# A change to a kernel

A Trainium2 kernel in Tile for eight cores. Each change is traced through the code before it is run; then its result is given, and at the end why.

## The inputs

From the reference program:

~~~python
kernel_name = 'mk_adaln_d1_jaxref_r4_60af2d'
~~~

The reference program's inputs, by name, type and shape, before any split over the cores:

~~~text
L0_attn_x: bfloat16 [4, 2048, 256]
L0_attn_Wq: bfloat16 [256, 256]
L0_attn_Wk: bfloat16 [256, 256]
L0_attn_Wv: bfloat16 [256, 256]
L0_attn_Wo: bfloat16 [256, 256]
L0_attn_bo: bfloat16 [256]
L0_attn_proj: bfloat16 [16, 64, 16]
L0_ffn_router_prob: bfloat16 [4, 512, 4]
L0_ffn_norm_w: bfloat16 [256]
L0_ffn_norm_b: bfloat16 [256]
L0_ffn_q_w: bfloat16 [256, 256]
L0_ffn_q_b: bfloat16 [256]
L0_ffn_k_w: bfloat16 [256, 256]
L0_ffn_k_b: bfloat16 [256]
L0_ffn_v_w: bfloat16 [256, 256]
L0_ffn_v_b: bfloat16 [256]
L0_ffn_o_w: bfloat16 [256, 256]
L0_ffn_o_b: bfloat16 [256]
L0_c: bfloat16 [4, 256]
L0_wmod: bfloat16 [256, 1536]
~~~

## The kernel

This version passes the check below. Parts that the changes do not touch are left out, as marked.

~~~python
import numpy as np
import ml_dtypes
import concourse.bass as bass
from concourse import mybir
from concourse.libnrt import (
    TRN2_NUM_CORES_PER_NODE,
    PhysicalAddress,
    get_dma_mask_from_physical,
    logical_to_physical_core_id,
)
BF = mybir.dt.bfloat16
F32 = mybir.dt.float32
ALU = mybir.AluOpType
ACTF = mybir.ActivationFunctionType
# ... lines 15 to 20 left out
EPS_LN = 1e-5
QBLOCKS = [(0, 512), (512, 256), (768, 128), (896, 128)]
# ... lines 23 to 27 left out
def _const_bf16():
    ident = np.eye(128, dtype=np.float32)
# ... lines 30 to 41 left out
    return np.concatenate([ident, ind, ind8, m2], axis=1).astype(ml_dtypes.bfloat16)
# ... lines 43 to 61 left out
def _engines(src, dst, count):
    free = get_dma_mask_from_physical(src, dst)
    mine = [e for e in range(16) if free >> e & 1][:count]
    return sum(1 << e for e in mine), len(mine)
def kernel(tc, ins, outs):
# ... lines 67 to 71 left out
    IN = {k.replace("L0_", ""): v for k, v in ins.items()}
    NB = len(QBLOCKS)
    with (
        tc.sbuf_pool(name="sb", bufs=1) as sb,
        tc.sbuf_pool(name="wk", bufs=2) as wk,
        tc.psum_pool(name="ps", bufs=2) as ps,
    ):
        KVloc = sb.tile([128, 8, 33], F32, name="KVloc")
        KVrem = sb.tile([128, 8, 33], F32, name="KVrem")
        KL = [sb.tile([128, 4, 512], BF, name=f"KL{g}") for g in range(2)]
        KR = [sb.tile([128, 4, 512], BF, name=f"KR{g}") for g in range(2)]
        VL = [sb.tile([128, 4, 8, 64], BF, name=f"VL{g}") for g in range(2)]
        VR = [sb.tile([128, 4, 8, 64], BF, name=f"VR{g}") for g in range(2)]
        OUTS = [sb.tile([128, n // 128, 256], BF, name=f"OUT{j}") for j, (_, n) in enumerate(QBLOCKS)]
        OREC = [nc.dram_tensor(f"orec{j}", [8, n // 128, 128, 256], BF) for j, (_, n) in enumerate(QBLOCKS)]
# ... lines 87 to 97 stand in the diff
                return ps.tile([128, 512], F32, tag="mm", name=name)
            def mmb(name="mmb"):
                return ps.tile([128, 512], BF, tag="mm", name=name)
            def acc(name="acc"):
                return ps.tile([128, 512], F32, tag="acc", name=name)
            ones_b = sb.tile([128, 128], BF, name="ones_b")
            nc.vector.memset(ones_b[:], 1.0)
            def keep_warm(n, src=None, dst=None):
                if dst is None:
                    dst = acc("warm")[:]
                for _ in range(n):
                    nc.tensor.matmul(dst, ones_b[:], WU if src is None else src, start=True, stop=True)
# ... lines 110 to 112 left out
            CBI = sb.tile([128, 128], BF, name="CBI")
            CB = sb.tile([128, 1066], BF, name="CB")
            CF = sb.tile([128, 527], F32, name="CF")
            WN = {}
            def load_w(eng, key):
                t = sb.tile([128, 2, 256], BF, name="wn_" + key)
                eng.dma_start(out=t[:], in_=IN[key].rearrange("(c p) d -> p c d", p=128))
                WN[key] = t
# ... lines 121 to 140 left out
            nc.sync.dma_start(out=CF[:], in_=cf_t[bass.ds(pid, 1), :, :].rearrange("o p f -> (o p) f"))
            BO = sb.tile([128, 256], BF, name="BO")
            OB = sb.tile([128, 256], BF, name="OB")
            nc.sync.dma_start(out=BO[:], in_=IN["attn_bo"][:].unsqueeze(0).to_broadcast([128, 256]))
# ... lines 145 to 148 left out
            for key in ("ffn_k_w", "ffn_q_w", "ffn_v_w", "ffn_o_w"):
                load_w(nc.sync, key)
            nc.sync.dma_start(out=OB[:], in_=IN["ffn_o_b"][:].unsqueeze(0).to_broadcast([128, 256]))
            QBb = sb.tile([128, 4], BF, name="QBb")
            VBb = sb.tile([128, 4], BF, name="VBb")
            nc.gpsimd.memset(VBb[:], 0.0)
            qbv = IN["ffn_q_b"].rearrange("(r a d) -> a d r", a=2, d=32)
            vbv = IN["ffn_v_b"].rearrange("(r a d) -> a d r", a=2, d=32)
            for a in range(2):
                for du in range(2):
                    nc.sync.dma_start(out=QBb[a * 64 + du * 32:a * 64 + du * 32 + 32, :], in_=qbv[a])
                nc.sync.dma_start(out=VBb[a * 64:a * 64 + 32, :], in_=vbv[a])
            ident = CBI[:]
# ... lines 162 to 164 left out
            qlim = CF[:, 13:14]
            coef = CF[:, 14:15]
# ... lines 167 to 169 left out
            nc.vector.memset(epsT[:], EPS_LN)
            ST = {}
            for nm in ("K", "Q"):
                ST[nm] = sb.tile([128, 1024], BF, name="ST" + nm)
            V1 = sb.tile([128, 8, 8, 33], BF, name="V1")
            nc.gpsimd.memset(V1[:, :, :, 32:33], 1.0)
            for g in range(2):
                nc.gpsimd.memset(VL[g][:, :, :, 32:64], 1.0)
# ... lines 178 to 189 left out
            def wtrans(key):
                tp = mmb("tr_w")
                for ic in range(2):
                    for oc in range(2):
                        nc.tensor.transpose(
                            tp[:, ic * 256 + oc * 128:ic * 256 + (oc + 1) * 128],
                            WN[key][:, oc, ic * 128:(ic + 1) * 128], ident,
                        )
                return tp
            def wcopy(key, tp, eng=None):
                t = sb.tile([128, 2, 256], BF, name="wt_" + key)
                if eng is None:
                    nc.scalar.copy(t[:].rearrange("p a b -> p (a b)"), tp[:])
                else:
# ... lines 204 to 209 stand in the diff
            mv = sb.tile([128, 8, 2], F32, name="mv")
            rs = sb.tile([128, 8], F32, name="rs")
            xh = sb.tile([128, 8, 256], BF, name="xh", tag="xh")
            hT = [sb.tile([128, 1024], BF, name=f"hT{c}") for c in range(2)]
            MC = sb.tile([128, 4], F32, name="MC")
            def stats(g):
                for t in range(4 * g, 4 * g + 4):
# ... lines 217 to 219 left out
            def xhat(g):
                for t in range(4 * g, 4 * g + 4):
                    nc.vector.tensor_scalar(
                        xh[:, t, :], X[:, t, :], mv[:, t, 0:1], rs[:, t:t + 1], ALU.subtract, ALU.mult
                    )
            def trans_h(g):
                tps = [mmb("tr_h") for c in range(2)]
                for i in range(4):
                    for c in range(2):
                        nc.tensor.transpose(
                            tps[c][:, i * 128:(i + 1) * 128], xh[:, 4 * g + i, c * 128:(c + 1) * 128], ident
                        )
                return tps
            def copy_h(g, c, tps):
                nc.scalar.activation(
                    hT[c][:, g * 512:(g + 1) * 512], tps[c][:], ACTF.Identity,
                    bias=MC[:, c:c + 1], scale=MC[:, 2 + c:3 + c],
# ... lines 237 to 245 left out
            def proj_mm(n, g):
                w = WT["attn_W" + n.lower()]
                pp = [acc("pT") for c in range(2)]
# ... lines 249 to 255 left out
            def proj_copy(n, g, pp):
                sl = slice(g * 512, (g + 1) * 512)
                for c in range(2):
                    nc.scalar.activation(FT[n][c][:, sl], pp[c][:], ACTF.Copy, scale=0.25)
                    nc.gpsimd.tensor_tensor(SQ[n][c][:, sl], FT[n][c][:, sl], FT[n][c][:, sl], ALU.mult)
            def norms(n, g):
                nn = mm("nn")
# ... lines 263 to 279 left out
            def pass1K(t):
                b = big("xw1")
# ... lines 282 to 285 left out
            def pass1Q(t):
                bs = [acc("xw1"), mm("xw1")]
# ... lines 288 to 301 left out
            def shift_a(n, g):
                sh = wk.tile([128, 4, 16], F32, name="sh")
                nc.gpsimd.tensor_tensor(
                    sh[:], MX[n][:, 4 * g:4 * g + 4, :], NN[n][:, 4 * g:4 * g + 4, :], ALU.add
# ... lines 306 to 310 left out
                nc.gpsimd.tensor_copy(out=sv[:, :, :, 0:16], in_=sh[:].unsqueeze(2).to_broadcast(bc))
                nc.gpsimd.tensor_tensor(
                    sv[:, :, :, 16:32], sh[:].unsqueeze(2).to_broadcast(bc), sv[:, :, :, 0:16], ALU.subtract
                )
            def shift_b(n, g):
                tp = mmb("tr_s")
                for i in range(4):
                    nc.tensor.transpose(tp[:, i * 128:(i + 1) * 128], SHB[n, g][:, i, :], ident)
                nc.scalar.copy(ST[n][:, g * 512:(g + 1) * 512], tp[:])
            def vproj(t2):
                p = mm("vp")
# ... lines 322 to 332 left out
            def pass2K(t):
                b = big("xw2")
# ... lines 335 to 342 left out
                EK[t] = wk.tile([128, 1024], BF, name="ek")
                nc.scalar.activation(EK[t][:], b[:], ACTF.Exp)
# ... lines 345 to 351 left out
            MR = sb.tile([128, 4, 256], F32, name="MR")
            SBr = MR[:, 1, :]
            CB1 = sb.tile([128, 256], F32, name="CB1")
            X1 = sb.tile([128, 8, 256], F32, name="X1")
            BHL = sb.tile([64, 256], BF, name="BHL")
            blo = wk.tile([128, 256], F32, name="sg", bufs=1)
            BOG = sb.tile([128, 256], F32, name="BOG")
            def modr(s):
                mr = mm("modr")
# ... lines 361 to 366 left out
            def clamp(i, name, eng):
                dst = sb.tile([128, 256], F32, name=name)
                sg = wk.tile([128, 256], F32, name="sg", bufs=1)
                ab = wk.tile([128, 256], F32, name="ab", bufs=1)
                eng.tensor_scalar(sg[:], MR[:, i, :], 0.0, 2.0, ALU.is_ge, ALU.mult)
                eng.tensor_scalar(sg[:], sg[:], -1.0, None, ALU.add)
                eng.tensor_tensor(ab[:], sg[:], MR[:, i, :], ALU.mult)
                eng.tensor_scalar(ab[:], ab[:], 0.25, None, ALU.max)
                eng.tensor_tensor(dst[:], sg[:], ab[:], ALU.mult)
                return dst
# ... lines 377 to 381 left out
            def wdup(key):
                tp = wtrans(key)
# ... lines 384 to 389 left out
            NE = 16
            def pair_send(transfers, sem):
                for arm in tc.SwitchCoreId([ET.Pool], n=4 * node):
                    lg = arm.logical
                    base = lg - lg % 8
                    me = arm.pa.phys
                    dst = _phys(base + ((lg % 8) ^ 1), arm.node_id_4)
                    mask, cnt = _engines(me, dst, NE)
                    assert cnt == NE, cnt
                    pa = PhysicalAddress.from_phys(dst)
                    for o, i in transfers:
                        cc.remote_dma(o, i, remote_sem=sem, pid=pa.pnc, routing_id=pa.rid, dma_engine_mask=mask)
# ... lines 402 to 405 left out
            nc.vector.tensor_scalar(e0[:], e0[:], 1.0, None, ALU.add)
            nc.vector.reciprocal(e0[:], e0[:])
            nc.vector.tensor_tensor(sil[:], cT[:], e0[:], ALU.mult)
# ... lines 409 to 412 left out
            mc = acc("modc")
# ... lines 414 to 420 left out
            nc.vector.tensor_scalar(MC[:, 2:4], mc[:, 2:4], 1.0, None, ALU.add)
            stats(1)
            copy_h(0, 0, th)
            tpp = ps.tile([128, 2048], BF, tag="big", name="tr_p")
            for c in range(2):
                for j in range(4):
                    nc.tensor.transpose(
                        tpp[:, c * 1024 + j * 128:c * 1024 + (j + 1) * 128], PJN[:, c, j, :], ident
# ... lines 429 to 432 left out
            rstd(rs[:, 4:8], mv[:, 4:8, 1])
# ... lines 434 to 449 left out
            for k in range(2):
                nc.gpsimd.tensor_copy(out=silb[:, k, :], in_=sil[:, k:k + 1].to_broadcast([128, 128]))
# ... lines 452 to 467 left out
            kvacc = acc("kvacc")
# ... lines 469 to 480 left out
            nc.gpsimd.tensor_scalar(CB1[:], MR[:, 2, :], 1.0, None, ALU.add)
# ... lines 482 to 495 left out
            GA = clamp(0, "GA", nc.gpsimd)
# ... lines 497 to 501 left out
            for s in range(2):
                nc.vector.tensor_tensor(NWM[:, 2 * s:2 * s + 2], NWC[:], CF[:, 2 * s:2 * s + 2], ALU.mult)
                nc.vector.tensor_tensor(NBM[:, 2 * s:2 * s + 2], NBC[:], CF[:, 2 * s:2 * s + 2], ALU.mult)
# ... lines 505 to 508 left out
            vs = mm("vs")
# ... lines 510 to 515 left out
            nc.vector.tensor_scalar(kvf, vs[:, 0:264], EPS_F, None, ALU.mult)
            kvmm(7)
            nc.vector.tensor_tensor(kvf, kvf, kvacc[:, 0:264], ALU.add)
            pair_send([(KVrem[:], KVloc[:])], s_kv)
# ... lines 520 to 522 left out
            def pass2Q(g, p2):
                sl = slice(g * 512, (g + 1) * 512)
                b = big("xwq")
                for i in range(2):
                    p = 2 * p2 + i
# ... lines 528 to 532 left out
                for i in range(2):
                    p = 2 * p2 + i
# ... lines 535 to 539 left out
                nc.scalar.activation(
                    EQ[:, 2 * p2:2 * p2 + 2, sl], b[:].rearrange("p (a b) -> p a b", a=2), ACTF.Exp
# ... lines 542 to 546 left out
            nc.vector.tensor_tensor(nw2[:], nwf[:], nwf[:], ALU.mult)
            KW2 = sb.tile([128, 2, 512], BF, name="KW2", tag="kw2")
            for ic in range(2):
                nc.vector.scalar_tensor_tensor(
                    KW2[:, ic, :], WD["ffn_k_w"][:, ic, :], nw2[:, ic:ic + 1], WD["ffn_k_w"][:, ic, :],
                    ALU.mult, ALU.mult,
# ... lines 553 to 557 left out
            nc.gpsimd.tensor_tensor(BOG[:], BO[:], GA[:], ALU.mult)
# ... lines 559 to 562 left out
            nc.gpsimd.tensor_tensor(BHL[32:33, :], blo[32:33, :], BHL[32:33, :], ALU.subtract)
            sgp = mm("sig")
# ... lines 565 to 569 left out
                    )
            for p in range(4):
                for ic in range(2):
                    nc.tensor.matmul(
                        sgp[:, 4 + p:5 + p], WD["ffn_k_w"][:, ic, p * 128:(p + 1) * 128], NBC[:, ic:ic + 1],
                        start=(ic == 0), stop=(ic == 1),
                    )
# ... lines 577 to 587 stand in the diff
            nc.vector.tensor_tensor(
                KVB[:, :, 0:32], KVloc[:, :, 0:32], M2[:, 0:32].unsqueeze(1).to_broadcast([128, 8, 32]), ALU.mult
            )
            nc.vector.tensor_tensor(
                KVB[:, :, 32:34], KVloc[:, :, 32:33].to_broadcast([128, 8, 2]),
                M2[:, 32:34].unsqueeze(1).to_broadcast([128, 8, 2]), ALU.mult,
            )
            nc.vector.tensor_scalar(
# ... lines 596 to 602 stand in the diff
            ma1 = sb.tile([128, 8, 2], F32, name="ma1")
            ra1 = sb.tile([128, 8], F32, name="ra1")
            sa2 = sb.tile([128, 8, 6], F32, name="sa2")
            ma2 = sb.tile([128, 8, 2], F32, name="ma2")
            ra2 = sb.tile([128, 8], F32, name="ra2")
            XN = [[sb.tile([128, 512], BF, name=f"XN{g}{c}") for c in range(2)] for g in range(2)]
# ... lines 609 to 614 stand in the diff
                    t, o = 4 * g + 2 * h + u, 512 * u
                    for p in range(8):
                        nc.tensor.matmul(
                            a[:, o + p * 34:o + (p + 1) * 34], EQ[:, p, t * 128:(t + 1) * 128], KVB[:, p, :],
                            start=(p == 0), stop=False, skip_group_check=True,
                        )
                    nc.tensor.matmul(
                        a[:, o:o + 272], ones_b[:], KVE[:].rearrange("p a b -> p (a b)"),
# ... lines 623 to 628 stand in the diff
                at = wk.tile([128, 2, 256], BF, name="at")
                for u in range(2):
                    nc.vector.tensor_tensor(
                        at[:, u, :].rearrange("p (r a d) -> p r a d", a=2, d=16),
                        av[:, u, :, 0:32].rearrange("p r (a d) -> p r a d", a=2),
                        dn[:, u, :, :].unsqueeze(3).to_broadcast([128, 8, 2, 16]), ALU.mult,
                    )
                AT[g, h] = at
            def wo_x(g, h):
                w = acc("wo")
                for u in range(2):
                    t, o = 4 * g + 2 * h + u, w[:, u * 256:(u + 1) * 256]
                    nc.tensor.matmul(o, ident, X[:, t, :], start=(u == 0), stop=False, skip_group_check=True)
                    nc.tensor.matmul(o, ones_b[0:64, :], BHL[:], start=False, stop=False, skip_group_check=True)
                WOS[g, h] = w
            def wo_t(g, h):
                tp = mmb("tr_a")
                for u in range(2):
                    for c in range(2):
                        nc.tensor.transpose(
                            tp[:, u * 256 + c * 128:u * 256 + (c + 1) * 128],
                            AT[g, h][:, u, c * 128:(c + 1) * 128], ident,
                        )
                aT = wk.tile([128, 2, 256], BF, name="aT")
                nc.scalar.copy(aT[:].rearrange("p a b -> p (a b)"), tp[:])
                AT[g, h] = aT
            def wo(g, h):
                for u in range(2):
                    o = WOS[g, h][:, u * 256:(u + 1) * 256]
                    for c in range(2):
                        nc.tensor.matmul(
                            o, AT[g, h][:, u, c * 128:(c + 1) * 128], WOG[:, c, :],
                            start=False, stop=(c == 1), skip_group_check=True,
                        )
            def x1copy(g, h):
                nc.scalar.copy(
                    X1[:, 4 * g + 2 * h:4 * g + 2 * h + 2, :].rearrange("p a b -> p (a b)"), WOS[g, h][:]
                )
            def x1(t):
                g, h, u = t // 4, t % 4 // 2, t % 2
                return WOS[g, h][:, u * 256:(u + 1) * 256] if g == 0 else X1[:, t, :]
            def back_a(ts):
                for t in ts:
                    nc.vector.bn_stats(sa1[:, t, :], x1(t))
                for t in ts:
# ... lines 674 to 684 stand in the diff
                for t in ts:
                    nc.vector.bn_stats(sa2[:, t, :], H2[:, t, :])
                for t in ts:
                    nc.vector.bn_aggr(ma2[:, t, :], sa2[:, t, :])
            def back_d(t, on_act=False):
                if on_act:
                    nm = wk.tile([128, 1], F32, name="nm")
                    nc.vector.scalar_tensor_tensor(
                        nm[:], ma2[:, t, 0:1], -1.0, ra2[:, t:t + 1], ALU.mult, ALU.mult
                    )
                    nc.scalar.activation(Y2[:, t, :], H2[:, t, :], ACTF.Identity, bias=nm[:], scale=ra2[:, t:t + 1])
                else:
                    nc.vector.tensor_scalar(
                        Y2[:, t, :], H2[:, t, :], ma2[:, t, 0:1], ra2[:, t:t + 1], ALU.subtract, ALU.mult
                    )
            def trans_y(g, c, on_act):
                tp = mmb("tr_y")
                for i in range(4):
                    nc.tensor.transpose(
                        tp[:, i * 128:(i + 1) * 128], Y2[:, 4 * g + i, c * 128:(c + 1) * 128], ident
                    )
                j = 2 * g + c
                if on_act:
                    nc.scalar.activation(
                        XN[g][c][:], tp[:], ACTF.Identity, bias=NBM[:, j:j + 1], scale=NWM[:, j:j + 1]
                    )
                else:
                    nc.vector.tensor_scalar(
                        XN[g][c][:], tp[:], NWM[:, j:j + 1], NBM[:, j:j + 1], ALU.mult, ALU.add
# ... lines 714 to 720 stand in the diff
                    )
                if i == 1:
                    nc.vector.tensor_scalar(QA[:, p, g * 512:(g + 1) * 512], m[:], QB[:, p:p + 1], qlim, ALU.add, ALU.max)
                elif on_act:
                    nc.scalar.activation(KL[g][:, p, :], m[:], ACTF.Identity, bias=KBI[:, p:p + 1])
                else:
                    nc.vector.tensor_scalar(KL[g][:, p, :], m[:], KBI[:, p:p + 1], None, ALU.add)
            def vv(g, i, on_act):
                m = mm("v2")
                for ic in range(2):
                    nc.tensor.matmul(
                        m[:, 0:256], XN[g][ic][:, i * 128:(i + 1) * 128], WT["ffn_v_w"][:, ic, :],
                        start=(ic == 0), stop=(ic == 1),
                    )
                src = m[:, 0:256].rearrange("p (h d) -> p h d", d=32)
                if on_act:
                    nc.scalar.copy(VL[g][:, i, :, 0:32], src)
# ... lines 738 to 876 stand in the diff
            steps = []
            def add_steps(j, p, kbs, first, last, kind):
                n = QBLOCKS[j][1]
                m = 512 // n
                for i in range(0, len(kbs), m):
                    steps.append(
# ... lines 883 to 892 left out
            for j in range(1, NB):
# ... lines 894 to 896 left out
            def emit_qk(st):
# ... lines 898 to 900 left out
                b = big("sc")
                for i, (rem, kg, kk) in enumerate(st["kbs"]):
                    Ks = (KL, KR)[rem][kg]
                    for ab in range(2):
                        rows = slice(ab * 64, ab * 64 + 64)
                        nc.tensor.matmul(
                            b[:, ab * 512 + i * n:ab * 512 + (i + 1) * n], Ks[rows, p, kk * 128:(kk + 1) * 128],
                            QA[rows, p, qs], start=True, stop=True, skip_group_check=True,
                        )
                st["b"] = b
            def emit_exp(st):
                P = wk.tile([128, 1024], BF, name="P", bufs=3)
                nc.scalar.activation(P[:], st["b"][:], ACTF.Exp, scale=0.0625)
                st["P"] = P
            def emit_pv(st):
                j, p, n = st["j"], st["p"], QBLOCKS[st["j"]][1]
                if st["start"]:
                    accs[p] = acc("pv")
                a = accs[p]
                for i, (rem, kg, kk) in enumerate(st["kbs"]):
                    Vs = (VL, VR)[rem][kg]
# ... lines 922 to 933 left out
                if st["kind"] == 1:
                    nc.vector.tensor_tensor(PART[p][:], PART[p][:], a[:], ALU.add)
                    a = PART[p]
                R = wk.tile([128, 512], F32, name="R")
                nc.vector.reciprocal(R[:, 0:n], a[:, 0:n])
                for ab in range(2):
                    o = ab * 64
                    nc.vector.tensor_tensor(
                        OT[o:o + 32, p, QBLOCKS[j][0]:QBLOCKS[j][0] + n], a[o:o + 32, 0:n], R[o + 32:o + 64, 0:n], ALU.mult
                    )
                fl = FLG[0][:, 8 * j:8 * j + 8] if j < NB - 1 else FLG[1][:]
# ... lines 945 to 948 left out
            def check_range(fl):
                m = fl.shape[-1]
                ok = wk.tile([128, m], F32, name="ok")
# ... lines 952 to 955 left out
                okm = wk.tile([128, 1], BF, name="okm")
                nc.vector.tensor_reduce(okm[:], ok[:], AX.X, ALU.min)
                cnt = mm("cnt")
                nc.tensor.matmul(cnt[0:1, 0:1], okm[:], ones_b[:, 0:1], start=True, stop=True)
                bad = wk.tile([128, 1], mybir.dt.int32, name="bad")
                nc.vector.tensor_scalar(bad[0:1, :], cnt[0:1, 0:1], 127.5, None, ALU.is_lt)
                return bad
            def redo_if(bad, blocks):
# ... lines 964 to 966 left out
                rv = nc.values_load(
                    bad[0:1, 0:1], engines=FBE, min_val=0, max_val=1,
                    skip_runtime_bounds_check_because="the value is the result of a comparison",
# ... lines 970 to 982 left out
            def true_max(q0, p, eng):
                to = acc("to")
                vd = KD[:, 2048:3072].rearrange("p (w k a d) -> p w k a d", w=4, k=4, a=2)
                eng.tensor_copy(out=KD[:, 3072:3200].unsqueeze(1), in_=QA[:, bass.ds(p, 1), bass.ds(q0, 128)])
                for u, (Ks, Vs) in enumerate(((KL, VL), (KR, VR))):
# ... lines 988 to 993 left out
                for ab in range(2):
                    rows = slice(ab * 64, ab * 64 + 32)
                    mx = wk.tile([128, 4], F32, name="mx")
                    sc = []
                    for u in range(2):
                        b = big("tsc")
                        sc.append(b)
# ... lines 1001 to 1007 left out
                    nc.vector.tensor_scalar(mx[:, 3:4], mx[:, 2:3], -0.0625, None, ALU.mult)
                    dd = wk.tile([128, 3], F32, name="dd")
                    Pt = []
                    for u in range(2):
                        P = wk.tile([128, 1024], BF, name="P", bufs=3)
                        Pt.append(P)
                        nc.scalar.activation(
                            P[:], sc[u][:], ACTF.Exp, bias=mx[:, 3:4], scale=0.0625,
                            accum_out=dd[:, u:u + 1],
                        )
                    nc.vector.tensor_tensor(dd[:, 2:3], dd[:, 0:1], dd[:, 1:2], ALU.add)
                    nc.vector.reciprocal(dd[:, 2:3], dd[:, 2:3])
                    ob = to[ab * 64:ab * 64 + 32, 0:128]
                    for u in range(2):
                        nc.vector.tensor_scalar(Pt[u][:], Pt[u][:], dd[:, 2:3], None, ALU.mult)
                        PT = wk.tile([128, 1024], BF, name="ek")
                        for kg in range(2):
                            tp = mmb("tpp")
                            for kk in range(4):
                                c0 = kg * 512 + kk * 128
                                nc.tensor.transpose(
                                    tp[:, kk * 128:(kk + 1) * 128], Pt[u][:, c0:c0 + 128], ident
                                )
                            nc.vector.tensor_copy(out=PT[:, kg * 512:(kg + 1) * 512], in_=tp[:])
# ... lines 1032 to 1038 left out
                    nc.vector.tensor_copy(
                        out=OT[ab * 64:ab * 64 + 32, bass.ds(p, 1), bass.ds(q0, 128)], in_=ob.unsqueeze(1)
                    )
            def out_rows(j):
                q0, n = QBLOCKS[j]
                g = q0 // 512
                for i in range(n // 128):
                    m = mm("op")
                    for p in range(4):
                        nc.tensor.matmul(
                            m[:, 0:256], OT[:, p, q0 + i * 128:q0 + (i + 1) * 128], OWS[g][:, p, :],
                            start=(p == 0), stop=(p == 3),
                        )
                    nc.vector.tensor_tensor(OUTS[j][:, i, :], m[:, 0:256], X1[:, q0 // 128 + i, :], ALU.add)
            def send_block(j):
                q0, n = QBLOCKS[j]
                NEO = 16
                for arm in tc.SwitchCoreId([ET.Pool], n=4 * node):
                    lg = arm.logical
                    r = lg % 8
                    dst = _phys(lg - r, arm.node_id_4)
                    if r == 0:
                        total = sum(
                            _engines(_phys(lg + s, arm.node_id_4), dst, NEO)[1] for s in range(1, 8)
                        )
                        cc.wait_inc(s_out[j], total, acquire=[OREC[j][:]])
                        continue
                    mask, cnt = _engines(arm.pa.phys, dst, NEO)
                    pa = PhysicalAddress.from_phys(dst)
                    cc.remote_dma(
                        OREC[j][r].rearrange("t p d -> p t d"), OUTS[j][:], remote_sem=s_out[j],
# ... lines 1070 to 1072 left out
                for arm in tc.SwitchCoreId([ET.SP], n=4 * node):
                    if arm.logical % 8 != 0:
                        continue
# ... lines 1076 to 1079 left out
            KD = sb.tile([128, 8192], BF, name="KD", tag="EQ")
            last = [i for i, st in enumerate(steps) if st["j"] == NB - 1]
            cut = last[6]
            bads = []
            for lo, hi in ((0, cut), (cut, len(steps))):
                for i in range(lo, lo + 2):
                    emit_qk(steps[i])
# ... lines 1087 to 1092 stand in the diff
                    if st["stop"] and st["kind"] and st["p"] == 3:
# ... lines 1094 to 1104 stand in the diff
                if lo == 0:
                    redo_if(bads[0], range(NB - 1))
                else:
                    redo_if(bads[1], [NB - 1])
                    send_block(NB - 1)
~~~

## The check

Each version is built for the chip and then run in the instruction-level simulator with its race detector on. The run must end, and the outputs must be finite and agree with the reference within bounds. A version can fail by a data race, a semaphore race, a deadlock, NaN or inf, wrong values, a read of memory that it has not written, or a refusal by the build. The simulator fills memory that was never written with NaN and refuses most reads of bytes that still belong to an earlier tile. Tile gives a tile its slot at its first write; tiles of one tag take their slots in the order in which the code first writes them, while other ready work may be reordered; a deadlock over slots is found when the kernel is built.

## Change 1, to the kernel above

~~~diff
--- before.py
+++ after.py
@@ -87,11 +87,11 @@
         coll = tc.collective(
             replica_groups=[list(range(8))],
             shared_outs=[KVrem[:]] + [t[:] for t in KR + VR + OREC],
-            sems=3 + NB,
+            sems=4 + NB,
         )
         with coll as cc:
-            s_kv, s_g0, s_g1 = cc.sems[:3]
-            s_out = cc.sems[3:]
+            s_kv, s_g0, s_g1, s_g2 = cc.sems[:4]
+            s_out = cc.sems[4:]
             def big(name="big"):
                 return ps.tile([128, 1024], F32, tag="big", name=name)
             def mm(name="mm"):
@@ -204,6 +204,9 @@
                     eng.tensor_copy(out=t[:].rearrange("p a b -> p (a b)"), in_=tp[:])
                 WT[key] = t
             def rstd(dst, var):
+                if dst.tensor is not rs[:].tensor:
+                    nc.gpsimd.tensor_scalar(dst, var, EPS_LN, -0.5, ALU.add, ALU.pow)
+                    return
                 nc.scalar.activation(dst, var, ACTF.Ln, bias=epsT[:])
                 nc.scalar.activation(dst, dst, ACTF.Exp, scale=-0.5)
             st6 = sb.tile([128, 8, 6], F32, name="st6")
@@ -577,11 +580,61 @@
             SGK = sb.tile([128, 8], F32, name="SGK")
             nc.vector.tensor_copy(out=SGK[:], in_=sgp[:, 0:8])
             KBI = sb.tile([128, 4], F32, name="KBI")
-            nc.vector.tensor_scalar(KBI[:], SGK[:, 0:4], 1e-30, None, ALU.add)
+            nc.gpsimd.tensor_scalar(KBI[:], SGK[:, 0:4], 1e-30, 0.5, ALU.add, ALU.pow)
+            nc.vector.scalar_tensor_tensor(KBI[:], KBI[:], coef, SGK[:, 4:8], ALU.mult, ALU.subtract)
             cc.wait_inc(s_kv, NE, acquire=[KVrem[:]])
             pass2Q(1, 0)
-            nc.scalar.activation(KBI[:], KBI[:], ACTF.Ln)
-            nc.scalar.activation(KBI[:], KBI[:], ACTF.Exp, scale=0.5)
+            OT = sb.tile([128, 4, 1024], BF, name="OT")
+            OWS = []
+            RC = []
+            GBX = []
+            VBB = sb.tile([128, 4, 128], BF, name="VBB")
+            def out_weights_a():
+                GB = clamp(3, "GB", nc.gpsimd)
+                GBX.append(GB)
+                OWN = sb.tile([128, 2, 512], BF, name="OWN", tag="kw2")
+                GBX.append(OWN)
+                nc.gpsimd.memset(OWN[:], 0.0)
+                nc.gpsimd.tensor_copy(
+                    out=OWN[:].rearrange("p c (a u d) -> p (c a) u d", u=2, d=32)[:, :, 0, :],
+                    in_=WN["ffn_o_w"][:].rearrange("p c (a d) -> p (c a) d", d=32),
+                )
+                for s in range(2):
+                    GBM = sb.tile([128, 256], F32, name=f"GBM{s}")
+                    GBX.append(GBM)
+                    nc.gpsimd.tensor_tensor(GBM[:], GB[:], CF[:, 15 + s * 256:15 + (s + 1) * 256], ALU.mult)
+                    OWS.append(sb.tile([128, 4, 256], BF, name=f"OWS{s}"))
+                    RC.append(sb.tile([128, 256], F32, name=f"RC{s}"))
+                    nc.gpsimd.tensor_tensor(RC[s][:], OB[:], GBM[:], ALU.mult)
+                for p in range(4):
+                    nc.gpsimd.tensor_copy(out=VBB[:, p, :], in_=VBb[:, p:p + 1].to_broadcast([128, 128]))
+                nc.gpsimd.memset(OT[:], 0.0)
+            def out_weights_b(ts):
+                for t in ts:
+                    nc.gpsimd.tensor_tensor(H2[:, t, :], H2[:, t, :], GBX[0][:], ALU.mult)
+                    nc.gpsimd.tensor_tensor(X1[:, t, :], X1[:, t, :], H2[:, t, :], ALU.add)
+            def out_weights_c(p2):
+                tp = mmb("tr_o")
+                for i in range(2):
+                    for oc in range(2):
+                        nc.tensor.transpose(
+                            tp[:, i * 256 + oc * 128:i * 256 + (oc + 1) * 128],
+                            GBX[1][:, oc, (2 * p2 + i) * 128:(2 * p2 + i + 1) * 128], ident,
+                        )
+                for i in range(2):
+                    for s in range(2):
+                        p = 2 * p2 + i
+                        nc.vector.scalar_tensor_tensor(
+                            OWS[s][:, p, :], tp[:, i * 256:(i + 1) * 256],
+                            CF[:, 4 + s * 4 + p:5 + s * 4 + p], GBX[2 + s][:], ALU.mult, ALU.mult,
+                        )
+            def out_weights_d(s):
+                rp = mm("rc")
+                for p in range(4):
+                    nc.tensor.matmul(rp[:, 0:256], VBB[:, p, :], OWS[s][:, p, :], start=(p == 0), stop=(p == 3))
+                nc.vector.tensor_tensor(RC[s][:], RC[s][:], rp[:, 0:256], ALU.add)
+                for t in range(4 * s, 4 * s + 4):
+                    nc.gpsimd.tensor_tensor(X1[:, t, :], X1[:, t, :], RC[s][:], ALU.add)
             KVB = sb.tile([128, 8, 34], BF, name="KVB")
             KVE = sb.tile([128, 8, 34], BF, name="KVE")
             nc.vector.tensor_tensor(KVloc[:], KVloc[:], KVrem[:], ALU.add)
@@ -596,7 +649,7 @@
                 KVE[:].rearrange("p a b -> p (a b)"), KVB[:].rearrange("p a b -> p (a b)"), EPS_F, None, ALU.mult
             )
             wdup("ffn_q_w")
-            nc.vector.scalar_tensor_tensor(KBI[:], KBI[:], coef, SGK[:, 4:8], ALU.mult, ALU.subtract)
+            out_weights_a()
             H2 = sb.tile([128, 8, 256], F32, name="H2")
             Y2 = sb.tile([128, 8, 256], BF, name="Y2", tag="xh")
             sa1 = sb.tile([128, 8, 6], F32, name="sa1")
@@ -609,6 +662,7 @@
             QA = sb.tile([128, 4, 1024], BF, name="QA")
             WOS = {}
             AT = {}
+            ND = {}
             def nd(g, h):
                 a = big("nd")
                 for u in range(2):
@@ -623,6 +677,9 @@
                         start=False, stop=True, skip_group_check=True,
                     )
                 av = a[:].rearrange("p (u f) -> p u f", u=2)[:, :, 0:272].rearrange("p u (r f) -> p u r f", f=34)
+                ND[g, h] = av
+            def ndd(g, h):
+                av = ND[g, h]
                 dn = wk.tile([128, 2, 8, 2], F32, name="dn")
                 nc.vector.tensor_scalar(dn[:], av[:, :, :, 32:34], 64.0 * EPS_F, None, ALU.add)
                 nc.vector.reciprocal(dn[:], dn[:])
@@ -674,11 +731,30 @@
                     nc.vector.bn_aggr(ma1[:, t, :], sa1[:, t, :])
             def back_b(ts):
                 for t in ts:
-                    nc.vector.scalar_tensor_tensor(
-                        H2[:, t, :], x1(t), ma1[:, t, 0:1], CB1[:], ALU.subtract, ALU.mult
-                    )
+                    if t == 3:
+                        nm = wk.tile([128, 1], F32, name="nm")
+                        nc.vector.scalar_tensor_tensor(
+                            nm[:], ma1[:, t, 0:1], -1.0, ra1[:, t:t + 1], ALU.mult, ALU.mult
+                        )
+                        nc.scalar.activation(
+                            H2[:, t, :], X1[:, t, :], ACTF.Identity, bias=nm[:], scale=ra1[:, t:t + 1]
+                        )
+                    elif t in (6, 7):
+                        nc.gpsimd.tensor_scalar(
+                            H2[:, t, :], X1[:, t, :], ma1[:, t, 0:1], ra1[:, t:t + 1], ALU.subtract, ALU.mult
+                        )
+                for t in ts:
+                    if t in (3, 6, 7):
+                        nc.gpsimd.tensor_tensor(H2[:, t, :], H2[:, t, :], CB1[:], ALU.mult)
+                        nc.gpsimd.tensor_tensor(H2[:, t, :], H2[:, t, :], SBr, ALU.add)
+                    else:
+                        nc.vector.scalar_tensor_tensor(
+                            H2[:, t, :], X1[:, t, :], ma1[:, t, 0:1], CB1[:], ALU.subtract, ALU.mult
+                        )
             def back_c(ts):
                 for t in ts:
+                    if t in (3, 6, 7):
+                        continue
                     nc.vector.scalar_tensor_tensor(
                         H2[:, t, :], H2[:, t, :], ra1[:, t:t + 1], SBr, ALU.mult, ALU.add
                     )
@@ -714,7 +790,7 @@
                     )
             def kq(g, p, i, on_act):
                 key = ("ffn_k_w", "ffn_q_w")[i]
-                m = mm("qk1") if g or p > 1 else (acc("qk0")[:] if i == 0 else big("qk0")[:, 0:512])
+                m = mm("qk1")
                 for ic in range(2):
                     nc.tensor.matmul(
                         m[:], WD[key][:, ic, p * 128:(p + 1) * 128], XN[g][ic][:], start=(ic == 0), stop=(ic == 1)
@@ -738,139 +814,116 @@
                 else:
                     nc.vector.tensor_copy(out=VL[g][:, i, :, 0:32], in_=src)
             def send_group(g):
-                pair_send([(KR[g][:], KL[g][:]), (VR[g][:], VL[g][:])], (s_g0, s_g1)[g])
+                if g == 0:
+                    pair_send([(KR[0][:, 0:2, :], KL[0][:, 0:2, :]), (VR[0][:], VL[0][:])], s_g0)
+                elif g == 1:
+                    pair_send([(KR[0][:, 2:4, :], KL[0][:, 2:4, :])], s_g2)
+                else:
+                    pair_send([(KR[1][:], KL[1][:]), (VR[1][:], VL[1][:])], s_g1)
             def recv_group(g):
-                cc.wait_inc((s_g0, s_g1)[g], 2 * NE, acquire=[KR[g][:], VR[g][:]])
+                if g == 0:
+                    cc.wait_inc(s_g0, 2 * NE, acquire=[KR[0][:, 0:2, :], VR[0][:]])
+                elif g == 1:
+                    cc.wait_inc(s_g2, NE, acquire=[KR[0][:, 2:4, :]])
+                else:
+                    cc.wait_inc(s_g1, 2 * NE, acquire=[KR[1][:], VR[1][:]])
             pass2Q(1, 1)
             nd(0, 0)
+            ndd(0, 0)
             WOG = sb.tile([128, 2, 256], BF, name="WOG")
             tp = wtrans("attn_Wo")
             for ic in range(2):
                 nc.vector.tensor_tensor(WOG[:, ic, :], tp[:, ic * 256:(ic + 1) * 256], GA[:], ALU.mult)
             pass2Q(1, 2)
             nd(0, 1)
+            ndd(0, 1)
             wo_x(0, 0)
             pass2Q(1, 3)
+            wo_t(0, 0)
             wo_x(0, 1)
-            wo_t(0, 0)
+            wo_t(0, 1)
             wo(0, 0)
-            wo_t(0, 1)
+            back_a((0, 1))
             wo(0, 1)
-            nd(1, 0)
-            back_a((0, 1))
-            back_b((0, 1))
             back_a((2, 3))
             rstd(ra1[:, 0:4], ma1[:, 0:4, 1])
-            back_b((2, 3))
             x1copy(0, 0)
             x1copy(0, 1)
+            back_b(range(4))
+            nd(1, 0)
             nd(1, 1)
             wo_x(1, 0)
             wo_x(1, 1)
-            wo_t(1, 0)
-            wo(1, 0)
             back_c(range(4))
             rstd(ra2[:, 0:4], ma2[:, 0:4, 1])
-            wo_t(1, 1)
-            wo(1, 1)
-            x1copy(1, 0)
             for t in (1, 3, 0, 2):
                 back_d(t, t % 2 == 1)
-            x1copy(1, 1)
             trans_y(0, 0, True)
-            trans_y(0, 1, False)
-            for p in range(2):
-                kq(0, p, 0, True)
-                kq(0, p, 1, True)
-                vv(0, p, True)
-            for p in range(2, 4):
-                vv(0, p, True)
+            trans_y(0, 1, True)
+            ndd(1, 0)
+            ndd(1, 1)
+            wo_t(1, 0)
+            kq(0, 0, 0, True)
+            kq(0, 0, 1, True)
+            vv(0, 0, True)
+            wo(1, 0)
+            wo_t(1, 1)
+            x1copy(1, 0)
+            vv(0, 1, True)
             def late_group(i):
-                if i < 2:
-                    kq(0, 2 + i, 0, False)
-                    kq(0, 2 + i, 1, False)
+                if i == 0:
+                    kq(0, 1, 0, True)
+                    kq(0, 1, 1, False)
+                    vv(0, 2, True)
                 if i == 1:
+                    vv(0, 3, True)
                     send_group(0)
+                    wo(1, 1)
+                    x1copy(1, 1)
+                if i == 2:
                     back_a(range(4, 6))
-                if i == 2:
+                if i in (3, 4):
+                    kq(0, i - 1, 0, False)
+                    kq(0, i - 1, 1, False)
+                if i == 3:
                     back_a(range(6, 8))
-                if i == 3:
+                if i == 4:
+                    send_group(1)
+                    rstd(ra1[:, 4:8], ma1[:, 4:8, 1])
+                if i == 5:
                     back_b(range(4, 8))
-                    rstd(ra1[:, 4:8], ma1[:, 4:8, 1])
-                if i == 4:
+                    back_c(range(4, 8))
+                    rstd(ra2[:, 4:8], ma2[:, 4:8, 1])
+                if i == 6:
                     recv_group(0)
-                if i == 5:
-                    back_c(range(4, 8))
-                if i == 9:
-                    rstd(ra2[:, 4:8], ma2[:, 4:8, 1])
                     for t in range(4, 8):
                         back_d(t)
-                if i in (12, 13):
-                    trans_y(1, i - 12, False)
-                if 14 <= i < 22:
-                    kq(1, (i - 14) // 2, i % 2, False)
+                    out_weights_b(range(4))
+                if i in (10, 11):
+                    trans_y(1, i - 10, False)
+                if 12 <= i < 20:
+                    p = (i - 12) // 2
                     if i % 2:
-                        vv(1, (i - 14) // 2, False)
-                if i == 21:
-                    send_group(1)
-                if i == 23:
+                        vv(1, p, False)
+                    else:
+                        kq(1, p, 0, False)
+                if i == 19:
+                    send_group(2)
+                    out_weights_b(range(4, 8))
+                if i == 20:
                     recv_group(1)
-            OT = sb.tile([128, 4, 1024], BF, name="OT")
+                if 20 <= i < 24:
+                    kq(1, i - 20, 1, False)
+                if i in (25, 26):
+                    out_weights_c(i - 25)
+                if i in (28, 29):
+                    out_weights_d(i - 28)
+                if i == 30:
+                    recv_group(2)
             PART = [sb.tile([128, 512], F32, name=f"PART{p}") for p in range(4)]
-            OWS = []
-            RC = []
             FLG = [sb.tile([128, 8 * (NB - 1)], F32, name="FLG0"), sb.tile([128, 8], F32, name="FLG1")]
             for t in FLG:
                 nc.gpsimd.memset(t[:], 1.0)
-            def out_weights():
-                late = sb.tile([128, 1], BF, name="late")
-                gate = nc.gpsimd.tensor_copy(out=late[:], in_=QA[:, 3, 1023:1024])
-                with tc.issue_after(gate.ins):
-                    nc.gpsimd.memset(OT[:], 0.0)
-                    out_weights_body()
-            def out_weights_body():
-                GB = clamp(3, "GB", nc.gpsimd)
-                GBM = [sb.tile([128, 256], F32, name=f"GBM{s}") for s in range(2)]
-                for s in range(2):
-                    nc.gpsimd.tensor_tensor(GBM[s][:], GB[:], CF[:, 15 + s * 256:15 + (s + 1) * 256], ALU.mult)
-                    OWS.append(sb.tile([128, 4, 256], BF, name=f"OWS{s}"))
-                    RC.append(sb.tile([128, 256], F32, name=f"RC{s}"))
-                OWN = sb.tile([128, 2, 512], BF, name="OWN", tag="kw2")
-                nc.gpsimd.memset(OWN[:], 0.0)
-                nc.gpsimd.tensor_copy(
-                    out=OWN[:].rearrange("p c (a u d) -> p (c a) u d", u=2, d=32)[:, :, 0, :],
-                    in_=WN["ffn_o_w"][:].rearrange("p c (a d) -> p (c a) d", d=32),
-                )
-                for p2 in range(2):
-                    tp = mmb("tr_o")
-                    for i in range(2):
-                        for oc in range(2):
-                            nc.tensor.transpose(
-                                tp[:, i * 256 + oc * 128:i * 256 + (oc + 1) * 128],
-                                OWN[:, oc, (2 * p2 + i) * 128:(2 * p2 + i + 1) * 128], ident,
-                            )
-                    for i in range(2):
-                        for s in range(2):
-                            p = 2 * p2 + i
-                            nc.vector.scalar_tensor_tensor(
-                                OWS[s][:, p, :], tp[:, i * 256:(i + 1) * 256],
-                                CF[:, 4 + s * 4 + p:5 + s * 4 + p], GBM[s][:], ALU.mult, ALU.mult,
-                            )
-                VBB = sb.tile([128, 4, 128], BF, name="VBB")
-                for p in range(4):
-                    nc.gpsimd.tensor_copy(out=VBB[:, p, :], in_=VBb[:, p:p + 1].to_broadcast([128, 128]))
-                for s in range(2):
-                    rp = mm("rc")
-                    for p in range(4):
-                        nc.tensor.matmul(
-                            rp[:, 0:256], VBB[:, p, :], OWS[s][:, p, :], start=(p == 0), stop=(p == 3)
-                        )
-                    nc.gpsimd.tensor_tensor(RC[s][:], OB[:], GBM[s][:], ALU.mult)
-                    nc.vector.tensor_tensor(RC[s][:], RC[s][:], rp[:, 0:256], ALU.add)
-                for t in range(8):
-                    nc.gpsimd.tensor_tensor(H2[:, t, :], H2[:, t, :], GB[:], ALU.mult)
-                    nc.gpsimd.tensor_tensor(X1[:, t, :], X1[:, t, :], H2[:, t, :], ALU.add)
-                    nc.gpsimd.tensor_tensor(X1[:, t, :], X1[:, t, :], RC[t // 4][:], ALU.add)
             LOC0 = [(0, 0, i) for i in range(4)]
             REM0 = [(1, 0, i) for i in range(4)]
             LATE = [(0, 1, i) for i in range(4)] + [(1, 1, i) for i in range(4)]
@@ -1087,6 +1140,8 @@
                 for i in range(lo, hi):
                     st = steps[i]
                     emit_exp(st)
+                    if i < 33:
+                        late_group(i)
                     if i + 2 < hi:
                         emit_qk(steps[i + 2])
                     emit_pv(st)
@@ -1094,11 +1149,8 @@
                         out_rows(st["j"])
                         if st["j"] >= NB - 2:
                             bads.append(check_range(FLG[st["j"] - NB + 2]))
-                    if i < 24:
-                        late_group(i)
                     if i == 33:
                         order.__exit__(None, None, None)
-                        out_weights()
                     if i == cut + 2:
                         for j in range(NB - 1):
                             send_block(j)
~~~

### Trace

**Step 1. Hunks, in order.**
- Semaphores: 3+NB to 4+NB (NB=4, so 8). `s_g2 = cc.sems[3]`, `s_out = cc.sems[4:]`.
- `rstd`: any destination other than `rs` goes to Pool, as add then pow.
- KBI: Pool pow replaces Ln/Exp, and the coef combination moves up. `OT`, `OWS`, `RC`, `VBB` and the pieces `out_weights_a..d` are defined here.
- `out_weights_a()` is called after `wdup("ffn_q_w")`. `OWN` has tag `kw2`; `clamp` uses tags `sg`, `ab`.
- `nd` is split into `nd`/`ndd`, with the PSUM view kept in `ND`.
- `back_b`/`back_c`: tiles 3, 6, 7 are normalised on ACT or Pool; all read `X1`.
- `kq`: always the `mm` tag.
- Sends and receives: three groups, KR[0] split over dim 1 (p).
- The schedule, `late_group` and its place before `emit_qk` change; the old `out_weights` is removed.

**Step 2. Semaphore counts.** Group 0 sends two transfers on `s_g0`, awaited by `2 * NE` = 32. Group 1 sends one on `s_g2`, awaited by `NE` = 16. Group 2 sends two on `s_g1`, awaited by 32. `assert cnt == NE` ties each transfer to 16 engines. Each semaphore serves one wait, and that wait needs every increment, so no partial sum can satisfy it. `s_out[j]` for j=0..3 is sems 4..7, disjoint from 0..3.

**Step 3. Does each send follow its data?** Group 0 at i=1 reads KL[0] p 0,1 and VL[0] rows 0..3. `kq(0,0,0)` precedes the loop and `kq(0,1,0)` runs at i=0. `vv(0,0)` and `vv(0,1)` precede the loop, `vv(0,2)` is at i=0, and `vv(0,3)` is at i=1 before `send_group(0)`. VL columns 32:64 come from the early memset. Group 1 at i=4 follows `kq(0,2,0)` at i=3 and `kq(0,3,0)` at i=4. Group 2 at i=19: `12 <= i < 20` gives `kq(1,p,0)` at 12, 14, 16, 18 and `vv(1,p)` at 13, 15, 17, 19, the last before the send. All bytes are written.

**Step 4. Does each receive precede its read?** The step list for block 0 stands in lines left out. The printed bounds: n=512 gives m=1, so LOC0 makes 4 steps per p and REM0 another 4. The passing version received group 0 after `emit_qk(steps[6])`, so no remote step sits before 7; with groups of four, the first is 8. Now `late_group(6)` precedes `emit_qk(steps[8])`, which suits. `recv_group(1)` at i=20 precedes `emit_qk(steps[22])`, so the p=2 remote steps must not start before 22. With pairs of p open (two `acc` slots), p=0,1 take 0..15, and p=2,3 take local 16..23 and remote 24..31; the first emission is i=22. All local before all remote would also put p=2 remote at 24. An interleaving with p=2 remote at 20 would read early, and the unseen lines alone exclude it. `recv_group(2)` at i=30 precedes `emit_qk(steps[32])`, where LATE would begin.

**Step 5. QA and local KL.** Step 4 (p=1) is emitted at i=2 after `kq(0,1,..)` at i=0. p=2 and 3 are made at i=3, 4, before step 8 is emitted at i=6. QA group 1 is made at 20..23, for blocks j≥1, past step 32. No early read.

**Step 6. Could holding both nd tiles jam `big`?** nd(1,0) and nd(1,1) fill both two-bank slots. `ndd(1,0)` and `ndd(1,1)` come before the loop's first `emit_qk`, and nothing between takes `big` because `kq` now uses `mm`. trans_y needs `Y2`, which hangs on `back_d`, not on a `big` slot. No cycle appears.

**Step 7. `acc`.** wo_x(0,0) and wo_x(0,1) hold both slots; x1copy(0,0) and (0,1) release them before wo_x(1,0) and (1,1) take them. wo(1,0) and x1copy(1,0) precede the loop, so `acc("pv")` for p=0 at i=0 takes that slot. wo(1,1) and x1copy(1,1) run at i=1, before p=1 starts at step 4. Each open group owns its bank, so no `start` from another group clears its bits; on PSUM the Trainium skill says a first matmul clears the bank × quadrants it writes.

**Step 8. Work tiles.** `at`: ndd(1,0) needs the tile read by wo_t(0,0), ndd(1,1) the one read by wo_t(0,1); both reads come earlier. `aT`: wo_t(1,0) reuses what wo(0,0) read. `nm` goes back_b t=3, then back_d t=1 and t=3, each with an ACT reader before reuse.
`OWN` follows KW2 in `kw2`; KW2's visible purpose ends with the `sgp` sums (some lines left out), before `SGK`. `sg`: GA, then `blo`, read at the BHL subtract, then GB. That order is the code's order.

**Step 9. Values in back_b.** Tile 3: Identity with scale ra1 and bias −mean·ra1, then ×CB1 and +SBr. Tiles 6, 7: (x−mean)·ra1, then the same. Others: (x−mean)·CB1, then ·ra1+SBr in `back_c`. These agree. ra1[0:4] is set before `back_b(range(4))`; ra1[4:8] is set at i=4 and used at i=5. X1 for tiles 0..3 is copied before back_b; tiles 4..7 are ready by i=1, before `back_a` at i=2 and 3. `back_c` skips only the affine part for 3, 6, 7; the statistics still cover all.

**Step 10. pow.** (var+EPS)^−0.5 equals exp(−0.5·ln(var+eps)), and (SGK+1e-30)^0.5 equals the old pair. The base is a variance or a sum with squared weights. Operands ma1, ra1, SGK and KBI are SBUF, so Pool's PSUM ban is respected. The Trainium skill does not say whether Pool's `tensor_scalar` takes pow; that stays open.

**Step 11. Output weights.** GBX is GB, OWN, GBM0, GBM1; `GBX[1]` and `GBX[2 + s]` match. RC = OB·GBM + rp as before. PSUM `tp` and `rp` are read by DVE, not Pool. H2 tiles 0..3 are scaled at i=6 after their back_d; 4..7 at i=19 after back_d at i=6. RC is complete at 28, 29, and `X1` gets it there, before out_rows, which needs a stopping step of p=3. The OT memset moves early and precedes every `OT` write in emission. `H2` is bound before `out_weights_b` is called. No tile grows.

**Step 12. Pool waits.** If the waits sit on Pool, the order is send 0, send 1, receive 0, send 2, receive 1, receive 2. Both cores of a pair send before awaiting the matching data, so neither blocks the other.

**Step 13. Weighing.** No certain fault emerges. Remaining doubts are the unseen step order and Pool's pow. The riskiest new access is the p=2 read of KR[0][:, 2:4], closed by `recv_group(1)` at i=20 ahead of `emit_qk(steps[i + 2])`, given p=2 remote steps from 22 on. The forecast is that the version will pass.

Verdict before the run: it passes the check (chance of passing: 79 in 100).

### Result

The version was refused by the build.

~~~text
AssertionError: tensor_scalar on nc.gpsimd: op0=add and op1=pow must each be one of bypass, add, subtract, mult, max, min, is_equal, is_gt, is_ge, is_le, is_lt, the Pool engine's TENSOR_SCALAR op set (neuron-cc: NCC_IXCG966 "Instruction engine check failed (Pool)"; a bit-vector op pair is a Vector-engine-only form there, NCC_IBIR766). not_equal and the bit-vector ops run on nc.vector.tensor_scalar; divide, pow, mod and abs_max on neither engine's tensor_scalar
~~~

## Trying a fix

The message says that `nc.gpsimd.tensor_scalar` got `op0=add` and `op1=pow`, and that pow is on neither engine's `tensor_scalar`; step 10 left just that open. Two printed lines form this pair: the early branch in `rstd`, taken for `ra1` and `ra2`, and the `KBI` line with `1e-30, 0.5`. The message does not name which was met first; both came with the change and both must go. A repair has to supply the power −0.5 of variance plus `EPS_LN` and the power 0.5 of the shifted sum. Moving the lines to Vector would meet the same refusal. The Ln and Exp activations still standing in `rstd` supply the first; the same pair, placed before the moved `coef` combination, supplies the second.

~~~diff
--- before.py
+++ after.py
@@ -205,7 +205,4 @@
                 WT[key] = t
             def rstd(dst, var):
-                if dst.tensor is not rs[:].tensor:
-                    nc.gpsimd.tensor_scalar(dst, var, EPS_LN, -0.5, ALU.add, ALU.pow)
-                    return
                 nc.scalar.activation(dst, var, ACTF.Ln, bias=epsT[:])
                 nc.scalar.activation(dst, dst, ACTF.Exp, scale=-0.5)
@@ -581,5 +578,7 @@
             nc.vector.tensor_copy(out=SGK[:], in_=sgp[:, 0:8])
             KBI = sb.tile([128, 4], F32, name="KBI")
-            nc.gpsimd.tensor_scalar(KBI[:], SGK[:, 0:4], 1e-30, 0.5, ALU.add, ALU.pow)
+            nc.vector.tensor_scalar(KBI[:], SGK[:, 0:4], 1e-30, None, ALU.add)
+            nc.scalar.activation(KBI[:], KBI[:], ACTF.Ln)
+            nc.scalar.activation(KBI[:], KBI[:], ACTF.Exp, scale=0.5)
             nc.vector.scalar_tensor_tensor(KBI[:], KBI[:], coef, SGK[:, 4:8], ALU.mult, ALU.subtract)
             cc.wait_inc(s_kv, NE, acquire=[KVrem[:]])
~~~

No printed line asks for pow any more, and both results come from instructions that the passing version used. `KBI` gets its root before `coef` and `SGK[:, 4:8]` enter. No tile or semaphore is added. The split sends and the new schedule keep their places; the build stopped before they could be tried, so an early remote read or a slot deadlock in the left-out step order is the main remaining risk. A pass is likely. Chance of passing: 84 in 100.

The patched version passed the check.

The pass confirms that the two `pow` lines were the whole fault and that the split sends, receives and new schedule hold in the simulator; the patched version was not run on a chip. The patch cures the fault for the check and adds no explicit wait. It gives up one part of the change: the roots for `ra1`, `ra2` and `KBI` return to ScalarE. No other printed line needs mending.

## Why change 1 failed

The rule comes from the build's message: `tensor_scalar` takes only listed ops on Pool, and a power is outside that list whatever memory the operands lie in. Before the change, the two roots were an `ACTF.Ln` and an `ACTF.Exp` on ScalarE, so neither met the rule. The new Pool form for tiles 6 and 7, `ALU.subtract, ALU.mult`, is inside the list and stands unchanged in the patched version.

On a chip. The build refuses this version, so no program exists and nothing reaches a chip.

The trace in hindsight. Step 10 reached the right lines but stopped short. It checked the arithmetic and the memory ("Operands ma1, ra1, SGK and KBI are SBUF"), then left Pool's `pow` open. Step 13 counted that among the remaining doubts, yet the forecast was a pass at 79, and the p=2 read of `KR[0][:, 2:4]` was named as the riskiest new access; the run of the patched version shows that read to be in order. The printed sign was that the passing kernel takes both roots, in `rstd` and for `KBI`, as an `ACTF.Ln` and `ACTF.Exp` pair, and no printed line of it gives `pow` to any engine. Two new uses of an unproved op deserved far more weight. The list itself appears only in the message.

Step 12 took up, under an "if", receives that are waits queued on Pool, which is not the case here. Printed `cc.wait_inc` calls without `block_collective=True` execute nothing; later accesses to the `acquire` buffers wait. Its conclusion about mutual blocking did not need that order.

Step 7 also says that each open group owns its bank. That is not so in `wo_x`: the halves `u` = 0 and 1 of `w` are two open groups in one bank. They are safe because only the first matmul there has `start=(u == 0)` true, and the halves use disjoint columns.

To carry over. When a change moves arithmetic to Pool's `tensor_scalar`, check each ALU op against the set that the build accepts for that engine, and not only the memory of its operands; `pow` is outside the set for Pool and, by the message, for the Vector engine's `tensor_scalar` too.
